# A change to a kernel

A Trainium2 kernel in raw Bass. Each change is traced through the code before it is run; then its result is given, and at the end why.

## The inputs

From the reference program:

~~~python
kernel_name = 'mk_gnn_ffn_d1_gnn_r8_116ae7'
~~~

The reference program's inputs, by name, type and shape:

~~~text
x: float32 [6250, 256]
src: int32 [100000]
dst: int32 [100000]
edge_attr_3: float32 [100000, 3]
L0_gnn_W: float32 [256, 256]
L0_gnn_a_src: float32 [8, 32]
L0_gnn_a_dst: float32 [8, 32]
L0_gnn_edge_W: float32 [256, 3]
L0_gnn_edge_b: float32 [256]
L0_gnn_bias: float32 [256]
L0_ffn_Wr: float32 [256, 8]
L0_ffn_br: float32 [8]
L0_ffn_ln_g: float32 [8, 256]
L0_ffn_ln_b: float32 [8, 256]
L0_ffn_W1: float32 [8, 256, 1024]
L0_ffn_b1: float32 [8, 1024]
L0_ffn_W2: float32 [8, 1024, 256]
L0_ffn_b2: float32 [8, 256]
~~~

## The kernel

This version passes the check below. Parts that the changes do not touch are left out, as marked.

~~~python
from contextlib import ExitStack
import concourse.bass as bass
from concourse import mybir
F32 = mybir.dt.float32
I32 = mybir.dt.int32
ALU = mybir.AluOpType
ACT = mybir.ActivationFunctionType
AX = mybir.AxisListType
ds = bass.ds
P = 128
N, IN, H, D, EF, E = 6250, 256, 8, 32, 3, 100000
X, HID, TOPK = 8, 1024, 2
HD = H * D
KH = IN // P
HW = H * (D + 1)
HS = HW + H
J = -(-N // P)
NP = J * P
# ... lines 19 to 31 stand in the diff
XS_TILES = MOE_TILES + 2
# ... lines 33 to 39 stand in the diff
W2_AT = W1_AT + W1_WORDS
W2_WORDS = HID // P * X * IN
# ... lines 42 to 48 stand in the diff
    pass
def semaphores(nc, ctx, *names):
    return [ctx.enter_context(nc.semaphore(n)) for n in names]
def merge_stats(nc, dve, st, mv, turn, merged, var_made):
    nc.vector.tensor_tensor(mv[:, 0, :], st[:, :, 1], st[:, :, 4], ALU.add).then_inc(merged, 1)
# ... lines 54 to 60 left out
def prepare(nc, c, d):
    with ExitStack() as ctx:
        (consts_made, zeros_made, w_loaded, small_loaded, hi_loaded, hi_row_made, val_in_psum, counted, t_made, t_stored,
         t_loaded, dve_step, wa_made, wa_copied, x_loaded, stats, merged, var_made, sd_made, rs_made, xn_made,
         xT_made, xT_copied, h_made, h_copied, rows_staged, rows_stored, xs_zeroed, ew_zeroed) = semaphores(
# ... lines 66 to 71 stand in the diff
                n *= s
            ap = c.arena[:, EX_AT + at:EX_AT + at + n]
# ... lines 74 to 77 left out
        stage_s = work(GT * (IN + HW) + 2 * IN, GT, H)
        w_nat = c.arena[:, W2_AT:W2_AT + KH * IN].rearrange("p (k i) -> p k i", k=KH)
# ... lines 80 to 92 stand in the diff
        sd = c.arena[:, W2_AT + 9500:W2_AT + 9500 + GT]
# ... lines 94 to 100 stand in the diff
        block = ctx.enter_context(nc.Block())
        @block.gpsimd
        def _(pool):
            ia = dict(allow_small_or_imprecise_dtypes=True)
            pool.iota(c.iota_row[:, :], [[1, P]], base=0, channel_multiplier=0, **ia).then_inc(consts_made, 1)
# ... lines 106 to 115 stand in the diff
            sp.dma_start(a_bd, d.a_bd.rearrange("(k p) h -> p k h", p=P)).then_inc(w_loaded, 16)
            for k in range(KH):
# ... lines 118 to 128 stand in the diff
            sp.dma_start(c.ln_g[:, :, :], d.ln_gT.rearrange("(k p) e -> p k e", p=P)).then_inc(small_loaded, 16)
            sp.dma_start(c.ln_b[:, :, :], d.ln_bT.rearrange("(k p) e -> p k e", p=P)).then_inc(small_loaded, 16)
            sp.wait_ge(zeros_made, 1)
            for q in range(XS_TILES // 4):
# ... lines 133 to 152 stand in the diff
            with act.Fori(0, GROUPS) as i:
                act.wait_ge(var_made, i + 1)
# ... lines 155 to 162 left out
        def _(pe):
            pe.sem_inc(h_made, 2)
            pe.wait_ge(w_loaded, 16 * (2 + KH))
            for k in range(KH):
                for m in range(KH):
                    last = nc.tensor.matmul(ps[:, 4, k * 2 * H:(k + 1) * 2 * H], w_nat[:, m, k * P:(k + 1) * P], a_bd[:, m, :],
# ... lines 169 to 171 left out
            for b in range(2):
                last = nc.tensor.matmul(ps[:, 5 + b, 0:T // 2], c.ones[0:1, 0:P], val_row[:, b * (T // 2):(b + 1) * (T // 2)],
# ... lines 174 to 177 left out
            with pe.Fori(0, GROUPS) as i:
                for k in range(GT):
                    pe.wait_ge(xn_made, i * GT + (GT + k + 1))
                    pe.wait_ge(xT_copied, i * GT + (k + 1))
                    for m in range(KH):
                        last = nc.tensor.transpose(ps[:, k % 2, m * P:(m + 1) * P], xn[:, k, m * P:(m + 1) * P], c.ident[:, :])
# ... lines 184 to 186 left out
                    pe.wait_ge(rows_staged, i * (2 * GT) + (2 * k + 2))
                    for m in range(KH):
# ... lines 189 to 194 stand in the diff
            dve.sem_inc(xT_copied, 2)
            dve.sem_inc(h_copied, 2)
            dve.sem_inc(rows_staged, 4)
            dve.sem_inc(rows_stored, 32)
# ... lines 199 to 205 stand in the diff
            wa = ps[:, 4, 0:KH * 2 * H].rearrange("p (k s h) -> p k s h", k=KH, s=2)
            nc.vector.tensor_copy(rhs_h[:, :, HW:HS], wa[:, :, 0, :]).then_inc(wa_copied, 1)
            nc.vector.tensor_copy(rhs_h[:, :, D:HW:D + 1], wa[:, :, 1, :]).then_inc(wa_copied, 1)
            dve.wait_ge(hi_loaded, 16)
# ... lines 210 to 213 left out
            for g in range(SG):
                if g:
                    dve.wait_ge(counted, g)
                nc.vector.tensor_scalar(below.rearrange("p (b t) -> p b t", b=2), ps[:, 5:7, 0:T // 2], slot_id[:, g:g + 1], None,
                                        ALU.is_lt).then_inc(dve_step, 1)
# ... lines 219 to 225 stand in the diff
                    nc.vector.bn_stats(st[:, k, :], xg[:, k, :]).then_inc(stats, 1)
                dve.wait_ge(stats, i * GT + GT)
# ... lines 228 to 231 left out
                for k in range(GT):
                    nc.vector.tensor_scalar(xn[:, k, :], xg[:, k, :], mv[:, 4, k:k + 1], rs[:, k:k + 1], ALU.subtract,
                                            ALU.mult).then_inc(xn_made, 1)
                dve.wait_ge(rows_stored, i * 32 + 32)
                for k in range(GT):
                    dve.wait_ge(h_made, i * GT + (k + 3))
# ... lines 238 to 292 stand in the diff
            with pool.Fori(0, TURNS // 2) as i:
                for b in range(2):
                    pool.wait_ge(idx_copied, i * 2 + (b + 1))
                    pool.wait_ge(gate_done, i * 2 + (b + 1))
                    nc.gpsimd.tensor_tensor(c.gate[:, :], c.ones[0:1, 0:1], c.ones[0:1, 0:1], ALU.add).then_inc(gate_done, 1)
                    for k in range(R):
                        pool.indirect_dma_start(gat[:, b, k, :], None, d.s_tab[:, :],
                                                bass.IndirectOffsetOnAxis(ap=c.idx[:, b, k:k + 1], axis=0)).then_inc(gathered[b], 16)
        @block.scalar
        def _(act):
# ... lines 303 to 381 stand in the diff
         back, ex_stored) = semaphores(
            nc, ctx, "m_dst", "m_step", "m_endsout", "m_endsin", "m_joinedout", "m_joinedin", "m_flipped", "m_taken",
            "m_alpha", "m_shifted", "m_exp", "m_back", "m_exstored")
        a = c.arena[:, W2_AT:W2_AT + FLAT]
        s = c.arena[:, EX_AT:EX_AT + FLAT]
# ... lines 387 to 393 stand in the diff
        ends = c.arena[:, at:at + CH * 4].rearrange("p (v c k) -> p v c k", v=2, k=2)
        joined = c.arena[:, at + CH * 4:at + CH * 6].rearrange("p (c k) -> p c k", k=2)
        chain_link = c.arena[0:H, at + CH * 6:at + CH * 6 + CHAIN + 1]
        chain_raw = c.arena[0:H, EX_AT:EX_AT + 2 * CHAIN]
        chain = c.arena[0:H, EX_AT + 2 * CHAIN:EX_AT + 3 * CHAIN]
        chain_dst = fwd[0:H, 0:CHAIN]
        chain_fwd = fwd[0:H, CHAIN:2 * CHAIN]
        chain_top = fwd[0:H, 2 * CHAIN:3 * CHAIN]
        chain_out = fwd[0:H, 3 * CHAIN:4 * CHAIN]
# ... lines 403 to 416 stand in the diff
            sp.dma_start(chain_raw, d.ends.rearrange("(h t) n -> h (t n)", h=H)).then_inc(ends_in, 16)
            sp.wait_ge(step, 17)
            sp.dma_start(d.joined.rearrange("(h t) n -> h (t n)", h=H), chain_out).then_inc(joined_out, 16)
# ... lines 420 to 423 left out
        def _(pe):
            for g, chunks in enumerate(fills):
# ... lines 426 to 428 left out
                for n, ch in enumerate(chunks):
                    last = nc.tensor.transpose(ps[:, g % 8, n * P:(n + 1) * P],
                                               s[:, ch * P:(ch + 1) * P], c.ident[:, :])
                last.then_inc(flipped, 1)
            for g, chunks in enumerate(fills):
# ... lines 434 to 436 left out
                for n, ch in enumerate(chunks):
                    last = nc.tensor.transpose(ps[:, g % 8, n * P:(n + 1) * P], fwd[:, ch * P:(ch + 1) * P], c.ident[:, :])
                last.then_inc(back, 1)
        @block.scalar
        def _(act):
# ... lines 442 to 449 left out
        def _(dve):
            for n in range(PARTS):
                cols = slice(n * PW, (n + 1) * PW)
# ... lines 453 to 501 left out
            for chunks in fills:
                cols = slice(chunks[0] * P, (chunks[-1] + 1) * P)
                nc.vector.tensor_tensor(fwd[:, cols], alpha[:, cols], top[:, cols], ALU.subtract).then_inc(shifted, 1)
            for g, chunks in enumerate(fills):
                dve.wait_ge(back, g + 1)
                n = len(chunks)
                nc.vector.tensor_copy(ex[:, chunks[0] * P:(chunks[-1] + 1) * P].rearrange("p (c t h) -> p c h t", c=n, h=H),
                                      ps[:, g % 8, 0:n * P].rearrange("p (c h t) -> p c h t", c=n, h=H)).then_inc(ex_stored, 1)
# ... lines 510 to 521 stand in the diff
        @block.sync
        def _(sp):
            for e in range(X):
                sp.dma_start(w1[:, :, e, :], d.W1[e].rearrange("(k p) n -> p k n", p=P)).then_inc(c.w1_loaded, 16)
# ... lines 526 to 579 stand in the diff
         fT_made, fT_copied, logits_made, logits_copied, den_step, b_made, b_added) = semaphores(
            nc, ctx, "t_x", "t_x2", "t_x2st", "t_st1", "t_mg1", "t_var1", "t_sd1", "t_rs1", "t_f", "t_st2", "t_mg2", "t_var2", "t_sd2",
            "t_rs2", "t_xn", "t_fT", "t_fTc", "t_lg", "t_lgc", "t_den", "t_bm", "t_ba")
        acc = c.arena[:, W2_AT:W2_AT + J * HW]
# ... lines 584 to 586 left out
        GW = GT * IN
# ... lines 588 to 590 left out
        at = EX_AT + 3 * GW
        fT = c.arena[:, at:at + 2 * IN].rearrange("p (b i) -> p b i", b=2)
        at = LOGITS_AT + J * X
# ... lines 594 to 599 left out
        ps = c.psum
# ... lines 601 to 603 left out
        def _(sp):
# ... lines 605 to 612 left out
        def _(pool):
# ... lines 614 to 618 left out
        def _(act):
# ... lines 620 to 630 left out
        def _(pe):
            pe.sem_inc(logits_made, 2)
            pe.wait_ge(c.w1_loaded, 16 * (X + 1))
            for n, (e, b) in enumerate(BIASES):
                if n >= 2:
                    pe.wait_ge(b_added, n - 1)
                for k in range(KH):
                    last = nc.tensor.matmul(ps[:, 4 + n % 2, :], c.ln_b[:, k, e:e + 1].to_broadcast([P, P]), w1[:, k, e, b * 512:(b + 1) * 512],
# ... lines 639 to 706 left out
        acc = c.arena[:, W2_AT:W2_AT + J * HW]
        logits = c.arena[:, LOGITS_AT:LOGITS_AT + J * X]
        C = J * X
        at = EX_AT
        def take(n):
            nonlocal at
            at += n
            assert at <= EX_AT + EX_WORDS
            return c.arena[:, at - n:at]
        same, score_, oh1, oh2, rest, total, before, tile_of = (take(C) for _ in range(8))
# ... lines 717 to 726 left out
        ps = c.psum
# ... lines 728 to 809 left out
def experts(nc, c, d):
    with ExitStack() as ctx:
# ... lines 812 to 818 left out
        at = EX_AT
        def take(n):
            nonlocal at
            at += n
            assert at <= EX_AT + EX_WORDS
            return c.arena[:, at - n:at]
# ... lines 825 to 830 left out
        ps = c.psum
        UP, PRET, DOWN, XT = 0, 2, 4, 6
# ... lines 833 to 924 left out
def combine(nc, c, d):
    with ExitStack() as ctx:
        (x_loaded, first_done, out_made, out_stored) = semaphores(nc, ctx, "c_x", "c_first", "c_out", "c_stored")
        gathered = semaphores(nc, ctx, *[f"c_gat{k}" for k in range(GT)])
        GW = GT * IN
# ... lines 930 to 934 left out
        def _(pool):
# ... lines 936 to 943 left out
        def _(sp):
# ... lines 945 to 951 left out
        def _(dve):
# ... lines 953 to 965 left out
def program(nc, d):
    c = Chip()
    with ExitStack() as ctx:
        def sb(name, shape, dt=F32):
            return ctx.enter_context(nc.sbuf_tensor(name, shape, dt))
        c.arena = sb("arena", [P, ARENA])
        c.psum = ctx.enter_context(nc.psum_tensor("psum", [P, 8, 512], F32))
        c.iota_row = sb("iota_row", [P, P])
        c.iota_p = sb("iota_p", [P, 1])
        c.ident = sb("ident", [P, P])
        c.tri = sb("tri", [P, P])
# ... lines 977 to 989 stand in the diff
        c.ln_g = sb("ln_g", [P, KH, X])
        c.ln_b = sb("ln_b", [P, KH, X])
        c.idx = sb("idx", [P, 2, R], I32)
        c.gate = sb("gate", [1, 1])
        c.pos_i = sb("pos_i", [P, TOPK * J], I32)
        c.gates = sb("gates", [P, TOPK * J])
        c.tile_e = sb("tile_e", [1, XS_TILES], I32)
# ... lines 997 to 1004 stand in the diff
        d.ends = nc.dram_tensor("ends", [P, CH * 4], F32).ap()
        d.joined = nc.dram_tensor("joined", [P, CH * 2], F32).ap()
        for stage in STAGES:
            stage(nc, c, d)
def kernel(**inputs):
    import numpy as np
    import concourse.bacc as bacc
# ... lines 1012 to 1020 stand in the diff
    a_bd = np.zeros((H, D, 2, H), f)
# ... lines 1022 to 1024 left out
    ew = np.zeros((EF + 1, H, D + 1), f)
    ew[:EF, :, :D] = np.asarray(inputs["L0_gnn_edge_W"]).T.reshape(EF, H, D)
# ... lines 1027 to 1034 stand in the diff
    }
    arrays = {k: np.ascontiguousarray(v) for k, v in arrays.items()}
# ... lines 1037 to 1046 left out
~~~

## The check

Each version is built for the chip and then run in the instruction-level simulator with its race detector on. The run must end, and the outputs must be finite and agree with the reference within bounds. A version can fail by a data race, a semaphore race, a deadlock, NaN or inf, wrong values, a read of memory that it has not written, or a refusal by the build. The simulator fills memory that was never written with NaN and refuses most reads of bytes that still belong to an earlier tile.

## Change 1, to the kernel above

~~~diff
--- before.py
+++ after.py
@@ -19,13 +19,12 @@
 GT = 7
 GROUPS = J // GT
 CT = 16
-T = -(-E // (P * CT)) * CT
-CH = T // CT
+SLOTS = -(-(-(-E // P) + J - 1) // CT) * CT
+T = SLOTS - J + 1
+CH = SLOTS // CT
 EP = T * P
-SLOTS = T + J - 1
 R = 8
 TURNS = SLOTS // R
-SRC_COLS = TURNS * R
 SG = -(-SLOTS // P)
 MOE_TILES = (TOPK * NP + X * (P - 1)) // P
 MOE_TILES += MOE_TILES % 2
@@ -33,7 +32,7 @@
 LN_EPS = 1e-5
 BIG = 1.5e38
 FLAT = CH * P
-CHAIN = T * 2
+CHAIN = SLOTS * 2
 assert GROUPS * GT == J and TURNS * R == SLOTS and XS_TILES % 4 == 0
 W1_AT = 0
 W1_WORDS = KH * X * HID
@@ -42,7 +41,7 @@
 B1_AT = W2_AT + W2_WORDS
 B1_WORDS = X * HID
 EX_AT = B1_AT + B1_WORDS
-EX_WORDS = T * H
+EX_WORDS = SLOTS * H
 ARENA = EX_AT + EX_WORDS
 LOGITS_AT = W2_AT + J * HW
 class Chip:
@@ -66,6 +65,8 @@
             nc, ctx, "p_consts", "p_zeros", "p_w", "p_small", "p_hi", "p_hirow", "p_val", "p_counted", "p_tmade", "p_tstored",
             "p_tloaded", "p_step", "p_wa", "p_wacopied", "p_x", "p_stats", "p_merged", "p_var", "p_sd", "p_rs", "p_xn",
             "p_xT", "p_xTcopied", "p_h", "p_hcopied", "p_staged", "p_stored", "p_xszero", "p_ewzero")
+        (tiles_gathered, rel_made, src_made, turned, turned_back, lists_stored, step2) = semaphores(
+            nc, ctx, "p_tilegat", "p_rel", "p_srcf", "p_turned", "p_back", "p_lists", "p_step2")
         def work(at, *shape):
             n = 1
             for s in shape:
@@ -80,13 +81,14 @@
         a_bd = c.arena[:, W2_AT + 512:W2_AT + 512 + KH * 2 * H].rearrange("p (k h) -> p k h", k=KH)
         hi_row = c.arena[0:1, W2_AT + 1024:W2_AT + 1024 + T]
         hi_tile = c.arena[0:1, W2_AT + 2048:W2_AT + 2048 + T]
+        j_col = c.arena[:, W2_AT + 6400:W2_AT + 6400 + SG]
+        j_col_i = c.arena[:, W2_AT + 6500:W2_AT + 6500 + SG]
         iota_t = c.arena[0:1, W2_AT + 3072:W2_AT + 3072 + T]
         val_row = c.arena[0:1, W2_AT + 4096:W2_AT + 4096 + T]
         below = c.arena[:, W2_AT + 5120:W2_AT + 5120 + T]
         slot_id = c.arena[:, W2_AT + 6144:W2_AT + 6144 + SG]
         t_col = c.arena[:, W2_AT + 6200:W2_AT + 6200 + SG]
         t_col_i = c.arena[:, W2_AT + 6300:W2_AT + 6300 + SG]
-        iota_s = c.arena[:, W2_AT + 7168:W2_AT + 7168 + SLOTS]
         zeros = c.arena[:, W2_AT + 8192:W2_AT + 8192 + 4 * IN]
         st = c.arena[:, W2_AT + 9300:W2_AT + 9300 + GT * 6].rearrange("p (k s) -> p k s", k=GT)
         mv = c.arena[:, W2_AT + 9400:W2_AT + 9400 + 5 * GT].rearrange("p (s k) -> p s k", k=GT)
@@ -94,7 +96,13 @@
         rs = c.arena[:, W2_AT + 9600:W2_AT + 9600 + GT]
         rhs_h = c.arena[:, W2_AT + 9728:W2_AT + 9728 + KH * HS].rearrange("p (k n) -> p k n", k=KH)
         h_all = c.arena[:, W1_AT:W1_AT + J * HW]
-        dst_i = c.arena[:, W2_AT + 12288:W2_AT + 12288 + T].bitcast(I32)
+        at = B1_AT
+        def slot_rows(words):
+            nonlocal at
+            at += SG * words
+            return c.arena[:, at - SG * words:at].rearrange("p (g e) -> p g e", g=SG)
+        dst_rows, src_rows, rel, src_f, ea_rows = (slot_rows(n) for n in (P, P, P, P, (EF + 1) * P))
+        assert at <= B1_AT + B1_WORDS
         xn = c.arena[:, W2_AT + 10496:W2_AT + 10496 + GT * IN].rearrange("p (k i) -> p k i", k=GT)
         eps = c.eps
         ps = c.psum
@@ -106,10 +114,15 @@
             pool.iota(c.iota_p[:, :], [[0, 1]], base=0, channel_multiplier=1, **ia).then_inc(consts_made, 1)
             pool.iota(iota_t, [[1, T]], base=0, channel_multiplier=0, **ia).then_inc(consts_made, 1)
             pool.iota(slot_id, [[P, SG]], base=0, channel_multiplier=1, **ia).then_inc(consts_made, 1)
-            pool.iota(iota_s, [[1, SLOTS]], base=0, channel_multiplier=0, **ia).then_inc(consts_made, 1)
             pool.memset(c.ones[:, :], 1.0).then_inc(consts_made, 1)
             pool.memset(eps[:, :], LN_EPS).then_inc(consts_made, 1)
             pool.memset(stage[:, :, :], 1.0).then_inc(consts_made, 1)
+            pool.wait_ge(t_made, 2)
+            for g in range(SG):
+                for rows, table in ((dst_rows, d.dst_rows), (src_rows, d.src_rows), (ea_rows, d.ea_rows)):
+                    rows = rows[:, g, :] if rows is ea_rows else rows[:, g, :].bitcast(I32)
+                    pool.indirect_dma_start(rows, None, table, bass.IndirectOffsetOnAxis(ap=t_col_i[:, g:g + 1].bitcast(I32), axis=0)
+                                            ).then_inc(tiles_gathered, 16)
         @block.sync
         def _(sp):
             sp.dma_start(w_nat, d.W.rearrange("(k p) i -> p k i", p=P)).then_inc(w_loaded, 16)
@@ -118,11 +131,9 @@
                 sp.dma_start(rhs_h[:, k, 0:HW].rearrange("p (h f) -> p h f", f=D + 1)[:, :, 0:D],
                              d.WT[k * P:(k + 1) * P, :].rearrange("p (h f) -> p h f", f=D)).then_inc(w_loaded, 16)
             with nc.allow_non_contiguous_dma(reason="last target of each edge tile"):
-                sp.dma_start(hi_row.bitcast(I32), d.dst_rows[0:EP].rearrange("(t e) -> e t", e=P)[P - 1:P, :]).then_inc(hi_loaded, 16)
+                sp.dma_start(hi_row.bitcast(I32), d.dst_rows.rearrange("t e -> e t")[P - 1:P, :]).then_inc(hi_loaded, 16)
             sp.wait_ge(ew_zeroed, 1)
             sp.dma_start(c.ew[0:EF + 1, :], d.ew).then_inc(small_loaded, 16)
-            sp.dma_start(dst_i, d.dst_cols).then_inc(small_loaded, 16)
-            sp.dma_start(c.src[:, :], d.src_cols).then_inc(small_loaded, 16)
             sp.dma_start(c.gnn_bias[:, :], d.gnn_bias.partition_broadcast(P)).then_inc(small_loaded, 16)
             sp.dma_start(c.wr[:, :, :], d.Wr.rearrange("(k p) e -> p k e", p=P)).then_inc(small_loaded, 16)
             sp.dma_start(c.br[:, :], d.br.partition_broadcast(P)).then_inc(small_loaded, 16)
@@ -133,20 +144,25 @@
                 sp.dma_start(d.xs[q * 4 * P:(q + 1) * 4 * P, :].rearrange("(p r) i -> p (r i)", r=4), zeros).then_inc(xs_zeroed, 16)
             sp.wait_ge(t_made, 2)
             with nc.allow_non_contiguous_dma(reason="column to row"):
-                sp.dma_start(d.slot_f.rearrange("(g p) -> p g", p=P), t_col).then_inc(t_stored, 16)
-                sp.dma_start(d.slot_i.rearrange("(g p) -> p g", p=P), t_col_i.bitcast(I32)).then_inc(t_stored, 16)
-            sp.wait_ge(t_stored, 32)
-            sp.dma_start(c.nj[:, :], d.slot_f[0:SLOTS].partition_broadcast(P)).then_inc(t_loaded, 16)
-            sp.dma_start(c.slot_t[:, :], d.slot_i.rearrange("(a s) -> a s", a=1)).then_inc(t_loaded, 16)
+                sp.dma_start(d.slot_j.rearrange("(g p) -> p g", p=P), j_col_i.bitcast(I32)).then_inc(t_stored, 16)
+            sp.wait_ge(t_stored, 16)
+            sp.dma_start(c.slot_j[:, :], d.slot_j.rearrange("(a s) -> a s", a=1)).then_inc(t_loaded, 16)
             with sp.Fori(0, GROUPS) as i:
                 sp.wait_ge(xn_made, i * GT + GT)
                 sp.dma_start(xg, d.x[ds(i * (GT * P), GT * P), :].rearrange("(k p) i -> p k i", p=P)).then_inc(x_loaded, 16)
                 sp.wait_ge(rows_staged, i * (2 * GT) + (2 * GT + 4))
                 sp.dma_start(d.h_tab[ds(i * (GT * P), GT * P), :].rearrange("(k p) i -> p k i", p=P), stage).then_inc(rows_stored, 16)
                 sp.dma_start(d.s_tab[ds(i * (GT * P), GT * P), :].rearrange("(k p) i -> p k i", p=P), stage_s).then_inc(rows_stored, 16)
+            sp.wait_ge(tiles_gathered, 16 * 3 * SG)
+            for g in range(SG):
+                sp.dma_start(d.ea_slots[:, g * P:(g + 1) * P, :].rearrange("f p e -> p f e"),
+                             ea_rows[:, g, :].rearrange("p (f e) -> p f e", f=EF + 1)).then_inc(lists_stored, 16)
+            sp.wait_ge(rel_made, 1)
+            sp.dma_start(d.rel.rearrange("(g p) e -> p g e", p=P), rel).then_inc(lists_stored, 16)
+            sp.wait_ge(lists_stored, 16 * (SG + 1))
             sp.wait_ge(rows_stored, 32 * GROUPS + 32)
-            sp.wait_ge(t_loaded, 32)
-            sp.wait_ge(small_loaded, 16 * 8)
+            sp.wait_ge(t_loaded, 16)
+            sp.wait_ge(small_loaded, 16 * 6)
             sp.wait_ge(xs_zeroed, 16 * (XS_TILES // 4))
         @block.scalar
         def _(act):
@@ -189,6 +205,14 @@
                         last = nc.tensor.matmul(ps[:, 2 + k % 2, 0:HS], xT[:, k % 2, m * P:(m + 1) * P], rhs_h[:, m, :],
                                                 start=(m == 0), stop=(m == KH - 1))
                     last.then_inc(h_made, 1)
+            for n, (rows, made) in enumerate(((rel, rel_made), (src_f, src_made))):
+                pe.wait_ge(made, 1)
+                for g in range(SG):
+                    if g in (0, 4) and n:
+                        pe.wait_ge(turned_back, g // 4 + 1)
+                    last = nc.tensor.transpose(ps[:, 6 + g // 4, g % 4 * P:(g % 4 + 1) * P], rows[:, g, :], c.ident[:, :])
+                    if g in (3, SG - 1):
+                        last.then_inc(turned, 1)
         @block.vector
         def _(dve):
             dve.sem_inc(xn_made, GT)
@@ -199,7 +223,7 @@
             dve.sem_inc(rs_made, 1)
             nc.vector.memset(c.ew[:, :], 0.0).then_inc(ew_zeroed, 1)
             nc.vector.memset(zeros, 0.0).then_inc(zeros_made, 1)
-            dve.wait_ge(consts_made, 8)
+            dve.wait_ge(consts_made, 7)
             nc.vector.tensor_scalar(c.ident[:, :], c.iota_row[:, :], c.iota_p[:, :], None, ALU.is_equal).then_inc(c.consts_ready, 1)
             nc.vector.tensor_scalar(c.tri[:, :], c.iota_row[:, :], c.iota_p[:, :], None, ALU.is_gt).then_inc(c.consts_ready, 1)
             dve.wait_ge(wa_made, 1)
@@ -219,7 +243,13 @@
                 dve.wait_ge(dve_step, 2 + g)
                 nc.vector.tensor_reduce(t_col[:, g:g + 1], below, AX.X, ALU.add).then_inc(counted, 1)
             dve.wait_ge(counted, SG)
-            nc.vector.tensor_scalar(t_col_i.bitcast(I32), t_col, float(T - 1), None, ALU.min).then_inc(t_made, 2)
+            nc.vector.tensor_scalar(t_col, t_col, float(T - 1), None, ALU.min).then_inc(step2, 1)
+            dve.wait_ge(step2, 1)
+            nc.vector.tensor_tensor(j_col, slot_id, t_col, ALU.subtract).then_inc(step2, 1)
+            nc.vector.tensor_copy(t_col_i.bitcast(I32), t_col).then_inc(t_made, 1)
+            dve.wait_ge(step2, 2)
+            nc.vector.tensor_scalar(j_col_i.bitcast(I32), j_col, float(HW), None, ALU.mult).then_inc(t_made, 1)
+            nc.vector.tensor_scalar(j_col, j_col, float(P), None, ALU.mult).then_inc(step2, 1)
             with dve.Fori(0, GROUPS) as i:
                 dve.wait_ge(x_loaded, i * 16 + 16)
                 for k in range(GT):
@@ -238,55 +268,55 @@
                     nc.vector.tensor_copy(stage[:, k, :].rearrange("p (h f) -> p h f", f=D + 1)[:, :, 0:D],
                                           ps[:, 2 + k % 2, 0:HW].rearrange("p (h f) -> p h f", f=D + 1)[:, :, 0:D]).then_inc(rows_staged, 1)
                     nc.vector.tensor_copy(stage_s[:, k, :], ps[:, 2 + k % 2, HW:HS]).then_inc(rows_staged, 1)
-            dve.wait_ge(t_loaded, 32)
-            turns = c.nj[64:65, :].rearrange("p (u k) -> p u k", k=R)
-            nc.vector.tensor_tensor(c.slot_w.rearrange("p (u k) -> p u k", k=R), turns, turns[:, :, 0:1].to_broadcast([1, TURNS, R]),
-                                    ALU.subtract).then_inc(dve_step, 1)
-            dve.wait_ge(dve_step, SG + 2)
-            nc.vector.tensor_tensor(c.nj[:, :], c.nj[:, :], iota_s, ALU.subtract).then_inc(dve_step, 1)
-            dve.wait_ge(dve_step, SG + 3)
-            nc.vector.tensor_scalar(c.nj[:, :], c.nj[:, :], float(P), None, ALU.mult).then_inc(dve_step, 1)
-            dve.wait_ge(dve_step, SG + 4)
-            nc.vector.tensor_scalar(c.slot_j[:, :], c.nj[32:33, :], -float(HW) / P, None, ALU.mult).then_inc(dve_step, 1)
-            dve.wait_ge(small_loaded, 16 * 8)
-            nc.vector.tensor_copy(c.dst_f[:, :], dst_i).then_inc(dve_step, 1)
+            dve.wait_ge(tiles_gathered, 16 * 3 * SG)
+            dve.wait_ge(step2, 3)
+            nc.vector.tensor_tensor(rel, dst_rows.bitcast(I32), j_col.unsqueeze(2).to_broadcast([P, SG, P]), ALU.subtract).then_inc(rel_made, 1)
+            nc.vector.tensor_copy(src_f, src_rows.bitcast(I32)).then_inc(src_made, 1)
+            for n, cols in enumerate((c.rel, c.src)):
+                for q in range(2):
+                    dve.wait_ge(turned, 2 * n + q + 1)
+                    slots = slice(q * 4 * P, min((q + 1) * 4 * P, SLOTS))
+                    nc.vector.tensor_copy(cols[:, slots], ps[:, 6 + q, 0:slots.stop - slots.start]).then_inc(turned_back, 1)
+            dve.wait_ge(turned_back, 4)
+def load_words(nc, row, engine):
+    _, values = nc.values_load_multi_w_load_instructions(
+        row, engines=(engine,), min_val=0, max_val=(J - 1) * HW,
+        skip_runtime_bounds_check_because="slot s has node tile s - t(s), from 0 to J - 1 as targets lie below N")
+    return values
 def score(nc, c, d):
     with ExitStack() as ctx:
-        (prod_done, red_done, add_done, relu_done, enc_done, hd_done, oht_done, gate_done, idx_copied, ea_zeroed) = semaphores(
-            nc, ctx, "s_prod", "s_red", "s_add", "s_relu", "s_enc", "s_hd", "s_oht", "s_gate", "s_idx", "s_eazero")
+        (prod_done, red_done, sum_done, relu_done, enc_done, hd_done, oht_done, gate_done, idx_copied) = semaphores(
+            nc, ctx, "s_prod", "s_red", "s_sum", "s_relu", "s_enc", "s_hd", "s_oht", "s_gate", "s_idx")
         ea_loaded = semaphores(nc, ctx, "s_ea0", "s_ea1")
-        dst_loaded = semaphores(nc, ctx, "s_dst0", "s_dst1")
+        rel_loaded = semaphores(nc, ctx, "s_rel0", "s_rel1")
         gathered = semaphores(nc, ctx, "s_gat0", "s_gat1")
-        AW = TURNS * R * H
-        a_all = c.arena[:, W2_AT:W2_AT + AW]
+        PR = R // 2
+        a_all = c.arena[:, W2_AT:W2_AT + SLOTS * H]
         h_all = c.arena[:, W1_AT:W1_AT + J * HW]
-        at = W2_AT + AW
+        at = W2_AT + SLOTS * H
         def take(n):
             nonlocal at
             at += n
             assert at <= B1_AT
             return c.arena[:, at - n:at]
-        renc = take(2 * R * HW)
+        renc = take(4 * HW).rearrange("p (b s n) -> p b s n", b=2, s=2)
         prod = take(4 * HW).rearrange("p (b s n) -> p b s n", b=2, s=2)
-        red = take(4 * H).rearrange("p (b s n) -> p b s n", b=2, s=2)
+        red = take(2 * R * H).rearrange("p (b n) -> p b n", b=2)
         gat = take(2 * R * H).rearrange("p (b k n) -> p b k n", b=2, k=R)
-        at = B1_AT
-        dstb = c.arena[:, EX_AT:EX_AT + 2 * R * P]
-        oht = c.arena[:, EX_AT + 2 * R * P:EX_AT + 3 * R * P].rearrange("p (k e) -> p k e", k=R)
-        ea = c.arena[:, B1_AT:B1_AT + 2 * R * P].rearrange("p (b k e) -> p b k e", b=2, k=R)
+        relb = c.arena[:, EX_AT:EX_AT + 2 * R * P].rearrange("p (b k e) -> p b k e", b=2, k=R)
+        oht = c.arena[:, EX_AT + 2 * R * P:EX_AT + 4 * R * P].rearrange("p (b k e) -> p b k e", b=2, k=R)
+        ea = c.arena[0:EF + 1, B1_AT:B1_AT + 2 * R * P].rearrange("p (b k e) -> p b k e", b=2, k=R)
         ps = c.psum
         block = ctx.enter_context(nc.Block())
         @block.sync
         def _(sp):
-            sp.wait_ge(ea_zeroed, 1)
+            sp.dma_start(relb[:, 0, :, :], d.rel[0:R, :].partition_broadcast(P)).then_inc(rel_loaded[0], 16)
             with sp.Fori(0, TURNS // 2) as i:
                 for b in range(2):
-                    t0 = sp.value_load(c.slot_t[0:1, ds(i * (2 * R) + b * R, 1)], min_val=0, max_val=T - 1)
-                    sp.wait_ge(enc_done, i * (2 * R) + (b + 1) * R)
-                    sp.dma_start(ea[0:EF + 1, b, :, :].rearrange("f k e -> f (k e)"), d.ea[:, ds(t0 * P, R * P)]).then_inc(ea_loaded[b], 16)
-                    sp.wait_ge(oht_done, i * (2 * R) + (b + 1) * R)
-                    sp.dma_start(dstb[:, b * R * P:(b + 1) * R * P].bitcast(I32),
-                                 d.dst_rows[ds(t0 * P, R * P)].partition_broadcast(P)).then_inc(dst_loaded[b], 16)
+                    sp.wait_ge(enc_done, i * (2 * PR) + (b + 1) * PR)
+                    sp.dma_start(ea[:, b, :, :], d.ea_slots[:, ds(i * (2 * R) + b * R, R), :]).then_inc(ea_loaded[b], 16)
+                    sp.wait_ge(oht_done, i * 2 + (b + 2))
+                    sp.dma_start(relb[:, 1 - b, :, :], d.rel[ds(i * (2 * R) + (b + 1) * R, R), :].partition_broadcast(P)).then_inc(rel_loaded[1 - b], 16)
         @block.gpsimd
         def _(pool):
             pool.sem_inc(gate_done, 1)
@@ -303,79 +333,63 @@
             act.sem_inc(relu_done, 2)
             with act.Fori(0, TURNS // 2) as i:
                 for b in range(2):
-                    act.wait_ge(add_done, i * (2 * R + 2) + (b * (R + 1) + 1))
+                    act.wait_ge(sum_done, i * 2 + (b + 1))
                     nc.scalar.copy(c.idx[:, b, :], c.src[:, ds(i * (2 * R) + b * R, R)]).then_inc(idx_copied, 1)
-                    act.wait_ge(prod_done, i * (2 * R) + (b + 1) * R)
-                    for q in range(R // 2):
-                        act.wait_ge(enc_done, i * (2 * R) + (2 * R + b * R + 2 * q + 2))
+                    for q in range(PR):
+                        act.wait_ge(prod_done, i * (2 * PR) + (b * PR + q + 1))
+                        act.wait_ge(enc_done, i * (2 * PR) + (2 * PR + b * PR + q + 1))
                         b0 = q % 2 * 2
-                        out = renc[:, (b * R + 2 * q) * HW:(b * R + 2 * q + 2) * HW].rearrange("p (s n) -> p s n", s=2)
-                        nc.scalar.activation(out, ps[:, b0:b0 + 2, 0:HW], ACT.Relu).then_inc(relu_done, 1)
+                        nc.scalar.activation(renc[:, q % 2, :, :], ps[:, b0:b0 + 2, 0:HW], ACT.Relu).then_inc(relu_done, 1)
         @block.tensor
         def _(pe):
-            pe.sem_inc(enc_done, 2 * R)
-            pe.sem_inc(hd_done, 2 * R)
+            pe.sem_inc(enc_done, 2 * PR)
+            pe.sem_inc(hd_done, 2)
             with pe.Fori(0, TURNS // 2) as i:
                 for b in range(2):
+                    js = load_words(nc, c.slot_j[0:1, ds(i * (2 * R) + b * R, R)], mybir.EngineType.PE)
                     pe.wait_ge(ea_loaded[b], i * 16 + 16)
-                    for q in range(R // 2):
+                    for q in range(PR):
                         b0 = q % 2 * 2
-                        pe.wait_ge(relu_done, i * R + (b * (R // 2) + q + 1))
-                        for k in (2 * q, 2 * q + 1):
-                            nc.tensor.matmul(ps[:, b0 + k % 2, 0:HW], ea[:, b, k, :], c.ew[:, :], start=True, stop=True).then_inc(enc_done, 1)
-                        js = [pe.value_load(c.slot_j[0:1, ds(i * (2 * R) + (b * R + k), 1)], min_val=0, max_val=(J - 1) * HW)
-                              for k in (2 * q, 2 * q + 1)]
-                        for k in (2 * q, 2 * q + 1):
-                            pe.wait_ge(oht_done, i * (2 * R) + (2 * R + b * R + k + 1))
-                            pe.wait_ge(prod_done, i * (2 * R) + (2 * R + b * R + k + 1 - 4))
-                            nc.tensor.matmul(ps[:, 4 + k % 4, 0:HW], oht[:, k, :], h_all[:, ds(js[k % 2], HW)],
-                                             start=True, stop=True).then_inc(hd_done, 1)
+                        pe.wait_ge(relu_done, i * (2 * PR) + (b * PR + q + 1))
+                        for k in range(2):
+                            last = nc.tensor.matmul(ps[:, b0 + k, 0:HW], ea[:, b, 2 * q + k, :], c.ew[0:EF + 1, :], start=True, stop=True)
+                        last.then_inc(enc_done, 1)
+                        if q == 0:
+                            pe.wait_ge(oht_done, i * 2 + (b + 3))
+                        pe.wait_ge(prod_done, i * (2 * PR) + (b * PR + q + 1))
+                        for k in range(2):
+                            last = nc.tensor.matmul(ps[:, 4 + b0 + k, 0:HW], oht[:, b, 2 * q + k, :], h_all[:, ds(js[2 * q + k], HW)],
+                                                    start=True, stop=True)
+                        last.then_inc(hd_done, 1)
         @block.vector
         def _(dve):
-            dve.sem_inc(prod_done, 2 * R)
-            dve.sem_inc(oht_done, 2 * R)
+            dve.sem_inc(prod_done, 2)
+            dve.sem_inc(oht_done, 2)
             dve.sem_inc(red_done, 2)
-            nc.vector.memset(ea[:, :, :, :], 0.0).then_inc(ea_zeroed, 1)
-            AB = R + 2
-            nc.vector.memset(a_all, 0.0).then_inc(add_done, AB)
-            def select(i, b, k, w):
-                dve.wait_ge(hd_done, i * (2 * R) + (b * R + k + R + 1))
-                nc.vector.tensor_scalar(oht[:, k, :], dstb[:, ds(w * P + b * R * P, P)].bitcast(I32),
-                                        c.nj[:, ds(i * (2 * R) + (b * R + k), 1)], c.iota_p[:, :],
-                                        ALU.add, ALU.is_equal).then_inc(oht_done, 1)
+            dve.sem_inc(sum_done, 2)
+            def select(b, loads):
+                dve.wait_ge(rel_loaded[b], loads * 16)
+                nc.vector.tensor_scalar(oht[:, b, :, :], relb[:, b, :, :], c.iota_p[:, :], None, ALU.is_equal).then_inc(oht_done, 1)
+            select(0, 1)
             with dve.Fori(0, TURNS // 2) as i:
                 for b in range(2):
-                    ws = [dve.value_load(c.slot_w[0:1, ds(i * (2 * R) + (b * R + k), 1)], min_val=0, max_val=R - 1) for k in range(R)]
-                    dve.wait_ge(dst_loaded[b], i * 16 + 16)
-                    for k in range(3):
-                        select(i, b, k, ws[k])
-                    for k in range(R):
-                        q = k // 2
-                        if k + 3 < R:
-                            select(i, b, k + 3, ws[k + 3])
-                        dve.wait_ge(relu_done, i * R + (b * (R // 2) + q + 3))
-                        dve.wait_ge(hd_done, i * (2 * R) + (2 * R + b * R + k + 1))
-                        if k % 2 == 0:
-                            dve.wait_ge(red_done, i * R + (b * (R // 2) + q + 1))
-                        nc.vector.tensor_tensor(prod[:, q % 2, k % 2, :], renc[:, ds(ws[k] * HW + b * R * HW, HW)], ps[:, 4 + k % 4, 0:HW],
+                    for q in range(PR):
+                        n = b * PR + q
+                        dve.wait_ge(relu_done, i * (2 * PR) + (n + 3))
+                        dve.wait_ge(hd_done, i * (2 * PR) + (n + 3))
+                        dve.wait_ge(red_done, i * (2 * PR) + (n + 1))
+                        nc.vector.tensor_tensor(prod[:, q % 2, :, :], renc[:, q % 2, :, :], ps[:, 4 + q % 2 * 2:6 + q % 2 * 2, 0:HW],
                                                 ALU.mult).then_inc(prod_done, 1)
-                        if k % 2 == 0:
-                            continue
-                        ts = [dve.value_load(c.slot_t[0:1, ds(i * (2 * R) + (b * R + m), 1)], min_val=0, max_val=T - 1) for m in (k - 1, k)]
-                        dve.wait_ge(prod_done, i * (2 * R) + (2 * R + b * R + k + 1))
-                        dve.wait_ge(add_done, i * (2 * R + 2) + (AB + b * (R + 1) + k - 1))
-                        nc.vector.tensor_reduce(red[:, q % 2, :, :], prod[:, q % 2, :, :].rearrange("p s (h f) -> p s h f", f=D + 1),
-                                                AX.X, ALU.add).then_inc(red_done, 1)
-                        dve.wait_ge(red_done, i * R + (b * (R // 2) + q + 3))
-                        for m in (k - 1, k):
-                            a_t = a_all[:, ds(ts[m % 2] * H, H)]
-                            dve.wait_ge(add_done, i * (2 * R + 2) + (AB + b * (R + 1) + m))
-                            nc.vector.tensor_tensor(a_t, a_t, red[:, q % 2, m % 2, :], ALU.add).then_inc(add_done, 1)
-                    a_r = a_all[:, ds(i * (2 * R * H) + b * R * H, R * H)]
+                        if q == 1:
+                            select(1 - b, i + 1 + b)
+                        dve.wait_ge(prod_done, i * (2 * PR) + (n + 3))
+                        if q == 0:
+                            dve.wait_ge(sum_done, i * 2 + (b + 1))
+                        nc.vector.tensor_reduce(red[:, b, 2 * q * H:(2 * q + 2) * H], prod[:, q % 2, :, :].rearrange("p s (h f) -> p (s h) f", f=D + 1), AX.X, ALU.add).then_inc(red_done, 1)
                     dve.wait_ge(gathered[b], i * (16 * R) + 16 * R)
-                    dve.wait_ge(add_done, i * (2 * R + 2) + (AB + b * (R + 1) + R))
-                    nc.vector.tensor_tensor(a_r, a_r, gat[:, b, :, :].rearrange("p k n -> p (k n)"), ALU.add).then_inc(add_done, 1)
-            dve.wait_ge(add_done, AB + TURNS * (R + 1))
+                    dve.wait_ge(red_done, i * (2 * PR) + ((b + 1) * PR + 2))
+                    nc.vector.tensor_tensor(a_all[:, ds(i * (2 * R * H) + b * R * H, R * H)], red[:, b, :],
+                                            gat[:, b, :, :].rearrange("p k n -> p (k n)"), ALU.add).then_inc(sum_done, 1)
 def softmax(nc, c, d):
     with ExitStack() as ctx:
         (dst_loaded, step, ends_out, ends_in, joined_out, joined_in, flipped, taken, alpha_made, shifted, exp_done,
@@ -387,7 +401,7 @@
         alpha = c.arena[:, W1_AT:W1_AT + FLAT]
         link = c.arena[:, W1_AT + FLAT:W1_AT + 2 * FLAT + 1]
         fwd = c.arena[:, B1_AT:B1_AT + FLAT]
-        targets = fwd.bitcast(I32)
+        targets = fwd
         top = c.arena[:, W2_AT + FLAT:W2_AT + 2 * FLAT]
         ex = c.arena[:, EX_AT:EX_AT + FLAT]
         at = B1_AT + FLAT
@@ -403,14 +417,14 @@
         ps = c.psum
         BANKC = 4
         fills = [range(g, min(g + BANKC, CH)) for g in range(0, CH, BANKC)]
-        PARTS = 7
+        PARTS = 4
         PW = FLAT // PARTS
         block = ctx.enter_context(nc.Block())
         @block.sync
         def _(sp):
             for h in range(H):
                 sp.dma_start(targets[h * CT:(h + 1) * CT, :].rearrange("t (c e) -> t c e", e=P),
-                             d.dst_rows[0:EP].rearrange("(c t e) -> t c e", t=CT, e=P)).then_inc(dst_loaded, 16)
+                             d.rel[0:SLOTS, :].rearrange("(c t) e -> t c e", t=CT)).then_inc(dst_loaded, 16)
             sp.wait_ge(step, 10)
             sp.dma_start(d.ends, ends.rearrange("p v c k -> p (v c k)")).then_inc(ends_out, 16)
             sp.wait_ge(ends_out, 16)
@@ -510,12 +524,12 @@
 def aggregate(nc, c, d):
     with ExitStack() as ctx:
         (oh_done, msg_done, sum_done, acc_done, gate_done, idx_copied) = semaphores(nc, ctx, "g_oh", "g_msg", "g_sum", "g_acc", "g_gate", "g_idx")
-        RR = 2 * R
-        gathered = semaphores(nc, ctx, *[f"g_gat{k}" for k in range(RR)])
+        PR = R // 2
+        gathered = semaphores(nc, ctx, *[f"g_gat{k}" for k in range(2 * PR)])
         acc = c.arena[:, W2_AT:W2_AT + J * HW]
-        ex = c.arena[:, EX_AT:EX_AT + T * H]
-        rows = c.arena[:, B1_AT:B1_AT + RR * HW].rearrange("p (k n) -> p k n", k=RR)
-        oh = c.arena[:, W2_AT + J * HW:W2_AT + J * HW + RR * P].rearrange("p (k n) -> p k n", k=RR)
+        ex = c.arena[:, EX_AT:EX_AT + SLOTS * H]
+        rows = c.arena[:, B1_AT:B1_AT + 2 * R * HW].rearrange("p (b k n) -> p b k n", b=2, k=R)
+        oh = c.arena[:, W2_AT + J * HW:W2_AT + J * HW + 2 * R * P].rearrange("p (b k n) -> p b k n", b=2, k=R)
         w1 = c.arena[:, W1_AT:W1_AT + W1_WORDS].rearrange("p (k e n) -> p k e n", k=KH, e=X)
         ps = c.psum
         block = ctx.enter_context(nc.Block())
@@ -526,54 +540,61 @@
         @block.gpsimd
         def _(pool):
             pool.sem_inc(gate_done, 1)
-            with pool.Fori(0, SLOTS // RR) as i:
-                for b in range(2):
-                    pool.wait_ge(idx_copied, i * RR + (b + 1) * R)
-                    pool.wait_ge(sum_done, i * RR + (b + 1) * R)
-                    pool.wait_ge(gate_done, i * 2 + (b + 1))
-                    nc.gpsimd.tensor_tensor(c.gate[:, :], c.ones[0:1, 0:1], c.ones[0:1, 0:1], ALU.add).then_inc(gate_done, 1)
-                    for k in range(b * R, (b + 1) * R):
-                        pool.indirect_dma_start(rows[:, k, :], None, d.h_tab[:, :],
-                                                bass.IndirectOffsetOnAxis(ap=c.idx[:, b, k % R:k % R + 1], axis=0)).then_inc(gathered[k], 16)
+            with pool.Fori(0, TURNS // 2) as i:
+                for b in range(2):
+                    for g in range(2):
+                        pool.wait_ge(idx_copied, i * 2 + (b + 1))
+                        pool.wait_ge(sum_done, i * (2 * PR) + (b * PR + (g + 1) * (PR // 2)))
+                        pool.wait_ge(gate_done, i * 4 + (b * 2 + g + 1))
+                        nc.gpsimd.tensor_tensor(c.gate[:, :], c.ones[0:1, 0:1], c.ones[0:1, 0:1], ALU.add).then_inc(gate_done, 1)
+                        for k in range(g * PR, (g + 1) * PR):
+                            pool.indirect_dma_start(rows[:, b, k, :], None, d.h_tab[:, :],
+                                                    bass.IndirectOffsetOnAxis(ap=c.idx[:, b, k:k + 1], axis=0)).then_inc(gathered[b * PR + k // 2], 16)
         @block.scalar
         def _(act):
-            with act.Fori(0, SLOTS // RR) as i:
-                for k in range(RR):
-                    act.wait_ge(sum_done, i * RR + (k + 1))
-                    t = act.value_load(c.slot_t[0:1, ds(i * RR + k, 1)], min_val=0, max_val=T - 1)
-                    nc.scalar.copy(c.idx[:, k // R, k % R:k % R + 1], c.src[:, ds(t, 1)]).then_inc(idx_copied, 1)
+            with act.Fori(0, TURNS // 2) as i:
+                for b in range(2):
+                    act.wait_ge(sum_done, i * (2 * PR) + (b + 1) * PR)
+                    nc.scalar.copy(c.idx[:, b, :], c.src[:, ds(i * (2 * R) + b * R, R)]).then_inc(idx_copied, 1)
         @block.tensor
         def _(pe):
-            pe.sem_inc(sum_done, RR)
-            with pe.Fori(0, SLOTS // RR) as i:
-                for k in range(RR):
-                    pe.wait_ge(oh_done, i * RR + (k + 1))
-                    pe.wait_ge(msg_done, i * RR + (k + 1))
-                    pe.wait_ge(acc_done, i * RR + (k + 1))
-                    nc.tensor.matmul(ps[:, k % 8, 0:HW], oh[:, k, :], rows[:, k, :], start=True, stop=True).then_inc(sum_done, 1)
+            pe.sem_inc(sum_done, 2 * PR)
+            with pe.Fori(0, TURNS // 2) as i:
+                for b in range(2):
+                    for q in range(PR):
+                        n = b * PR + q
+                        if q == 0:
+                            pe.wait_ge(oh_done, i * 2 + (b + 1))
+                        pe.wait_ge(msg_done, i * (2 * PR) + (n + 1))
+                        pe.wait_ge(acc_done, i * (4 * PR) + (2 * n + 2))
+                        for k in range(2):
+                            last = nc.tensor.matmul(ps[:, 2 * q + k, 0:HW], oh[:, b, 2 * q + k, :], rows[:, b, 2 * q + k, :], start=True, stop=True)
+                        last.then_inc(sum_done, 1)
         @block.vector
         def _(dve):
             nc.vector.memset(acc, 0.0).then_inc(acc_done, 8)
-            def take(i, k, j):
-                dve.wait_ge(sum_done, i * RR + (RR + k + 1))
-                dve.wait_ge(acc_done, i * RR + (8 + k))
-                a_j = acc[:, ds(j, HW)]
-                nc.vector.tensor_tensor(a_j, a_j, ps[:, k % 8, 0:HW], ALU.add).then_inc(acc_done, 1)
-            with dve.Fori(0, SLOTS // RR) as i:
+            def take(i, n, j):
+                dve.wait_ge(sum_done, i * (2 * PR) + (2 * PR + n + 1))
+                for k in range(2):
+                    dve.wait_ge(acc_done, i * (4 * PR) + (8 + 2 * n + k))
+                    a_j = acc[:, ds(j[k], HW)]
+                    nc.vector.tensor_tensor(a_j, a_j, ps[:, 2 * (n % PR) + k, 0:HW], ALU.add).then_inc(acc_done, 1)
+            with dve.Fori(0, TURNS // 2) as i:
                 js = []
-                for k in range(RR):
-                    t = dve.value_load(c.slot_t[0:1, ds(i * RR + k, 1)], min_val=0, max_val=T - 1)
-                    js.append(dve.value_load(c.slot_j[0:1, ds(i * RR + k, 1)], min_val=0, max_val=(J - 1) * HW))
-                    dve.wait_ge(sum_done, i * RR + (k + 1))
-                    nc.vector.tensor_scalar(oh[:, k, :], c.iota_row[:, :], c.dst_f[:, ds(t, 1)], c.nj[:, ds(i * RR + k, 1)],
-                                            ALU.subtract, ALU.is_equal).then_inc(oh_done, 1)
-                    dve.wait_ge(gathered[k], i * 16 + 16)
-                    row = rows[:, k, :].rearrange("p (h f) -> p h f", f=D + 1)
-                    nc.vector.tensor_tensor(row, row, ex[:, ds(t * H, H)].unsqueeze(2).to_broadcast([P, H, D + 1]), ALU.mult).then_inc(msg_done, 1)
-                    if k >= 2:
-                        take(i, k - 2, js[k - 2])
-                take(i, RR - 2, js[RR - 2])
-                take(i, RR - 1, js[RR - 1])
+                for b in range(2):
+                    js += load_words(nc, c.slot_j[0:1, ds(i * (2 * R) + b * R, R)], mybir.EngineType.DVE)
+                    dve.wait_ge(sum_done, i * (2 * PR) + (b + 1) * PR)
+                    nc.vector.tensor_tensor(oh[:, b, :, :], c.iota_row[:, :].unsqueeze(1).to_broadcast([P, R, P]),
+                                            c.rel[:, ds(i * (2 * R) + b * R, R)].unsqueeze(2).to_broadcast([P, R, P]), ALU.is_equal).then_inc(oh_done, 1)
+                    for q in range(PR):
+                        n = b * PR + q
+                        dve.wait_ge(gathered[n], i * 32 + 32)
+                        row = rows[:, b, 2 * q:2 * q + 2, :].rearrange("p k (h f) -> p (k h) f", f=D + 1)
+                        nc.vector.tensor_tensor(row, row, ex[:, ds(i * (2 * R * H) + 2 * n * H, 2 * H)].unsqueeze(2).to_broadcast([P, 2 * H, D + 1]),
+                                                ALU.mult).then_inc(msg_done, 1)
+                        if n:
+                            take(i, n - 1, js[2 * n - 2:2 * n])
+                take(i, 2 * PR - 1, js[-2:])
 def attend(nc, c, d):
     with ExitStack() as ctx:
         (x_loaded, x2_made, x2_stored, stats1, merged1, var1, sd1, rs1, f_made, stats2, merged2, var2, sd2, rs2, xn_made,
@@ -977,13 +998,9 @@
         c.ones = sb("ones", [P, P])
         c.eps = sb("eps", [P, 1])
         c.ew = sb("ew", [P, HW])
-        c.src = sb("src", [P, SRC_COLS], I32)
-        c.dst_f = sb("dst_f", [P, T])
-        c.nj = sb("nj", [P, SLOTS])
-        slot_rows = sb("slot_rows", [65, SG * P], I32)
-        c.slot_t = slot_rows[0:1, :]
-        c.slot_j = slot_rows[32:33, 0:SLOTS]
-        c.slot_w = slot_rows[64:65, 0:SLOTS]
+        c.src = sb("src", [P, SLOTS], I32)
+        c.rel = sb("rel", [P, SLOTS])
+        c.slot_j = sb("slot_j", [1, SG * P], I32)
         c.gnn_bias = sb("gnn_bias", [P, HD])
         c.wr = sb("wr", [P, KH, X])
         c.br = sb("br", [P, X])
@@ -997,8 +1014,9 @@
         (c.consts_ready, c.alpha_sum, c.w1_loaded, c.w2_loaded) = semaphores(nc, ctx, "consts_ready", "m_alphasum", "w1_loaded", "w2_loaded")
         d.h_tab = nc.dram_tensor("h_tab", [NP, HW], F32)
         d.s_tab = nc.dram_tensor("s_tab", [NP, H], F32)
-        d.slot_f = nc.dram_tensor("slot_f", [SG * P], F32)
-        d.slot_i = nc.dram_tensor("slot_i", [SG * P], I32)
+        d.slot_j = nc.dram_tensor("slot_j_list", [SG * P], I32)
+        d.rel = nc.dram_tensor("rel_list", [SG * P, P], F32)
+        d.ea_slots = nc.dram_tensor("ea_slots", [EF + 1, SG * P, P], F32)
         d.xs = nc.dram_tensor("xs", [XS_TILES * P, IN], F32)
         d.ys = nc.dram_tensor("ys", [MOE_TILES * P, IN], F32)
         d.x2 = nc.dram_tensor("x2", [NP, IN], F32)
@@ -1012,9 +1030,9 @@
     from concourse.bass_utils import run_bass_kernel_spmd as run
     f = np.float32
     x = np.concatenate([np.asarray(inputs["x"]), np.zeros((NP - N, IN), f)])
-    src = np.concatenate([np.asarray(inputs["src"]), np.zeros(SRC_COLS * P - E, np.int32)])
-    dst = np.concatenate([np.asarray(inputs["dst"]), np.full(EP + R * P - E, NP - 1, np.int32)])
-    ea = np.zeros((EF + 1, EP + R * P), f)
+    src = np.concatenate([np.asarray(inputs["src"]), np.zeros(EP - E, np.int32)])
+    dst = np.concatenate([np.asarray(inputs["dst"]), np.full(EP - E, NP - 1, np.int32)])
+    ea = np.zeros((EF + 1, EP), f)
     ea[:EF, :E] = np.asarray(inputs["edge_attr_3"]).T
     ea[EF] = 1.0
     W = np.ascontiguousarray(inputs["L0_gnn_W"])
@@ -1027,8 +1045,8 @@
     ew[EF, :, :D] = np.asarray(inputs["L0_gnn_edge_b"]).reshape(H, D)
     ew[EF, :, D] = 1.0
     arrays = {
-        "x": x, "src_cols": src.reshape(SRC_COLS, P).T, "dst_rows": dst, "dst_cols": dst[:EP].reshape(T, P).T,
-        "ea": ea, "W": W, "WT": W.T, "a_bd": a_bd.reshape(HD, 2 * H), "ew": ew.reshape(EF + 1, HW),
+        "x": x, "src_rows": src.reshape(T, P), "dst_rows": dst.reshape(T, P),
+        "ea_rows": ea.reshape(EF + 1, T, P).swapaxes(0, 1).reshape(T, (EF + 1) * P), "W": W, "WT": W.T, "a_bd": a_bd.reshape(HD, 2 * H), "ew": ew.reshape(EF + 1, HW),
         "gnn_bias": inputs["L0_gnn_bias"], "Wr": inputs["L0_ffn_Wr"], "br": inputs["L0_ffn_br"],
         "ln_gT": np.asarray(inputs["L0_ffn_ln_g"]).T, "ln_bT": np.asarray(inputs["L0_ffn_ln_b"]).T,
         "W1": inputs["L0_ffn_W1"], "b1": inputs["L0_ffn_b1"], "W2": inputs["L0_ffn_W2"], "b2": inputs["L0_ffn_b2"],
~~~

### Trace

1. The diff, in order.
- Constants: `SLOTS`, `T`, `CH` are re-derived; `CHAIN` and `EX_WORDS` now follow `SLOTS`.
- `prepare`: new semaphores, `j_col` columns, five slot buffers in B1, 21 gathers, stores of `rel` and `ea_slots`, 14 transposes into banks 6 and 7, new t/j arithmetic.
- `score`: one select per turn, slots taken in pairs, no scatter-add.
- `softmax`: keys come from `d.rel`, `PARTS` 4.
- `aggregate`: work in pairs, one one-hot write per turn.
- `program` and host: tables reshaped, `dst_f`, `nj`, `slot_t`, `slot_w` gone.

2. Constants. ceil(100000/128) = 782 and J = 49, so 830 rounds up to SLOTS = 832. T = 784, as before. CH goes from 49 to 52, FLAT from 6272 to 6656, CHAIN from 1568 to 1664. SG = 7, TURNS = 104. The arena grows 1536 bytes per partition while `dst_f` frees 3136; total space shrinks.

3. `prepare` buffers. B1 takes 4·896 + 3584 = 7168 of 8192 words. `j_col` at 6400 and `j_col_i` at 6500 lie clear of `t_col` (6200), `t_col_i` (6300) and `zeros` (8192). `consts_made` counts seven producers once `iota_s` leaves, and the wait is 7. `small_loaded` loses two loads, 8 to 6. Both agree.

4. t and j arithmetic. `min` raises `step2` to 1, the subtract waits for it and raises it to 2, and `j_col_i` waits for 2. The gathers wait for `t_made` 2, which needs both writers. Is the last line safe, where `j_col` is scaled in place right after `j_col_i` reads it with no wait? The read is earlier on the same engine, and the Trainium skill's VectorE page says a next op does not start until the pipe empties; its warning concerns a read after a write. This is a write after a read, so the data stays right; a residual doubt concerns only the race detector. The readers of the scaled `j_col` wait for `step2` 3.

5. Gathers and transposes. 21 gathers give 336, and both waits ask for 16·3·7. Bank 6 formerly held `val`; its DVE readers precede `rel_made`. `turned` runs 1, 2, 3, 4 at g = 3 and 6 of each list. The second list waits for `turned_back` 1 before bank 6 and 2 before bank 7. The second copy covers slots 512 to 831, 320 columns out of 384 written. `lists_stored` gets 8 stores and waits for 128.

6. `score` loads. Do prefetches overwrite live data? Turn m = 2i+b loads the other half of `relb` after `oht_done` m+2. Two are given in advance and the select of turn m-1 makes 2+m. That closes it. The last prefetch reads rows 832 to 839 of 896, all stored. `rel_loaded[0]` has one load ahead, matching `select(0, i+2)`. `ea[b]` waits for `enc_done` 8i+4(b+1), which is turn m-2 finished.

7. `score` compute. For pair n, PE waits for `relu_done` n+1 and `prod_done` n+1, both with two in advance, so pair n-2 has left the banks. DVE waits for n+3 on `relu_done` and `hd_done`, meaning pair n itself. `prod` is reused after `red_done` n+1. For turn 0, pair 1, `select(1, 1)` waits for 16 on `rel_loaded[1]`, and that load needs only `enc_done` 4 and `oht_done` 2, both given in advance, so no cycle forms. For the last turn, pair 415, the counts follow the same offsets. `oht[1-b]` is rewritten after a `hd_done` from the current turn; the TensorE page states that matmuls complete in program order, so the previous turn's readers are finished. `red[b]` waits for the sum of turn m-2.

8. `aggregate`. Row halves: `sum_done` has 8 in advance, and the wait 8i+4b+2(g+1) is exactly the last pair of that half two turns earlier. Each `gathered` semaphore gets two DMAs and waits for 32i+32, the full count. PE's `acc_done` 8i+2n+2 means pair n-4 was taken from the same two banks. Each `take` waits for the previous add. `oh` ends at W2+14984, inside 16384.

9. Meaning of the keys. A split tile occupies consecutive slots with j and j+1. Its `rel` drops by 128, so a link between the two slots would need first target = last target + 128, impossible for sorted targets. A real segment continues in adjacent slots with one j. Foreign edges have a zero one-hot column, and their scores stay finite.

10. `softmax` space. `link` ends at 2·6656+1 = 13313 in W1, and `top` at 13312 in W2: both fit. `at = B1_AT + FLAT`, then `chain_link` starts at 6656 + 312 and has 1665 words, ending at 8633. B1 holds 8192. Does its tail fall on live data? It covers EX words 0 to 440 on partitions 0 to 7, where `chain_raw` begins. Formerly the end was 6272 + 294 + 1569 = 8135, which fitted. So the overlap is new and no assert stops it.

11. Whether it harms depends on order. `chain_raw` arrives by `ends_in`, and `chain` and `chain_dst` have their own places, EX+3328 and `fwd`. If both are filled from `chain_raw` before `chain_link` is written, the raw words are dead. A link row is naturally made from `chain_dst`, which exists only after that copy. An edge memset made before the load would instead be overwritten. The DVE lines that decide are left out. The `fwd` slices end at 4·1664 = 6656, exactly FLAT.

12. Weighing. The counts close throughout `prepare`, `score` and `aggregate`. Two doubts remain: the new `chain_link` overlap, which would give wrong values or a race only if the link row is touched while the raw row is live, and the unwaited in-place `j_col`. The printed layout favours a copy out of the raw row first, so neither is shown to fail. The riskiest new access is that `chain_link` tail, closed by the separate `chain` and `chain_dst`. The forecast is a pass, with reserve.

Verdict before the run: it passes the check (chance of passing: 63 in 100).

### Result

The version failed with a data race.

~~~text
RaceCondition: Single-core race (core 0)
WRITE(arena) without proper synchronization with prior op READ(arena) which is DVE instruction #1338, but this WRITE is only synchronized with DVE instructions through #1337.
Prior Instruction I-1461 : DVE TensorCopy wait:S[m_endsin]>=16 out=[dt.float32@arena_set+44288:[[47616, 8], [1, 1664]]] in=[dt.float32@arena_set+40960:[[47616, 8], [2, 52], [208, 16], [1, 2]]]  update:S[m_step]++1
Current Instruction I-1463 : DVE Memset out=[dt.float32@arena_set+39736:[[47616, 8], [1664, 2]]] mode=Const constant=4276204006  update:S[m_alphasum]++1
~~~

## Trying a fix

Step 10 found this overlap. The Memset from arena word 39736 writes `chain_link`'s two ends; the second, word 41400, lies inside `chain_raw` (40960 to 44287), still read by DVE #1338. The link needs 1665 private words; W1 behind `link` has 3071, B1 behind `joined` only 1224.

~~~diff
--- before.py
+++ after.py
@@ -408,5 +408,5 @@
         ends = c.arena[:, at:at + CH * 4].rearrange("p (v c k) -> p v c k", v=2, k=2)
         joined = c.arena[:, at + CH * 4:at + CH * 6].rearrange("p (c k) -> p c k", k=2)
-        chain_link = c.arena[0:H, at + CH * 6:at + CH * 6 + CHAIN + 1]
+        chain_link = c.arena[0:H, W1_AT + 2 * FLAT + 1:W1_AT + 2 * FLAT + 2 + CHAIN]
         chain_raw = c.arena[0:H, EX_AT:EX_AT + 2 * CHAIN]
         chain = c.arena[0:H, EX_AT + 2 * CHAIN:EX_AT + 3 * CHAIN]
~~~

The new row takes W1 words 13313 to 14977, inside 16384 and behind `link`, so it meets neither `chain_raw` nor any other printed softmax slice. Its width and instructions stay the same, so no count moves. The W1 loads of `aggregate` follow in a later block, as they already must for `alpha`. The left-out DVE lines may hide a second fault, such as a count tied to `PARTS`; a pass is still the likelier end. Chance of passing: 79 in 100.

The patched version passed the check.

In the passing run the check found no unordered access to the moved row and no second fault; the patched version was not run on a chip. The patch cures the fault and gives up nothing of the change. "The link needs 1665 private words" is too strong: a wait between the read and the memset could order that pair too, though in lines that are left out.

## Why change 1 failed

The rule that decides comes from the message: for this pair, a write after a read of shared bytes needs synchronization although both run on one engine, and issue order does not supply it. Before the change no wait was needed here, because `chain_link` ended at word 40902, below `EX_AT` at 40960.

Harm on a chip is unclear. The Trainium skill's VectorE page says that a next op waits for the pipe to empty, but also that one not held starts earlier; it measures stale reads after writes, not this order.

The trace in hindsight. Step 10 had the sums right and noted that "no assert stops it". Step 11 then let the overlap go. It assumed that a copy issued first leaves the raw words dead, which takes issue order for synchronization, and it considered an edge memset only before the load. No printed `softmax` hunk adds a wait for the new sharing.

Step 4 made the same shortcut: it quoted the rule that a next op waits for the pipe to empty and left out that one not held starts earlier. Its in-place `j_col` line also stands in the patched version, so the checker accepted it there; what distinguishes it is not shown. Step 12 named a real collision as the riskiest access and yet counted it as closed. Step 8 also misread one count: PE's `acc_done` wait is `i * (4 * PR) + (2 * n + 2)`, which is 16i+2n+2 and not 8i+2n+2; its conclusion about pair n-4 holds with the right number.

To carry over. When a change enlarges regions carved by hand from one arena, recompute every region's end against its neighbours; if two newly overlap, look for a semaphore wait between their accesses, even on one engine, and do not take issue order alone as proof that the check will pass, although it accepted the in-place `j_col` line without a wait.
